# Spreading parameter, packing and first-map transfers over the DMA queues: weight loads and the expert pack stores in the norm stage, and the reduced-map loads in the gating stage

A Trainium2 kernel in raw Bass, reviewed for correctness before it was run.

## The reference

~~~python
import numpy as np
import jax
import jax.numpy as jnp
def _softmax(x, axis=-1):
    return jax.nn.softmax(x, axis=axis)
def _gelu(x):
    return jax.nn.gelu(x, approximate=True)
def _silu(x):
    return jax.nn.silu(x)
def _sigmoid(x):
    return jax.nn.sigmoid(x)
def _layernorm(x, axis=-1, eps=1e-05):
    m = jnp.mean(x, axis=axis, keepdims=True)
    v = jnp.var(x, axis=axis, keepdims=True)
    return (x - m) / jnp.sqrt(v + eps)
def _scatter_add(tgt, idx, src, axis=0):
    return tgt.at[idx].add(src)
def _segment_sum(src, seg, n):
    return jax.ops.segment_sum(src, seg, n)
kernel_name = 'mk_metaformer_d1_conv_nchw256_r4_0c400a'
def setup_inputs(seed: int=0):
    np.random.seed(seed)
    _w = jnp.asarray
    def _rec_inputs():
        import jax
        import jax.numpy as jnp
        _gk = jax.random.key(seed)
        x = -0.0003957 + 1 * jax.random.normal(jax.random.fold_in(_gk, 1), (16, 64, 56, 56), jnp.float32)
        return x
    x = _rec_inputs()
    def _L0_conv_setup():
        import jax, jax.numpy as jnp
        import numpy as np
        B, C, H, W = (16, 64, 56, 56)
        K = 7
        G = 16
        RR = 4
        CR = C // RR
        EPS = 1e-05
        key = jax.random.key(seed)
        ks = jax.random.split(key, 7)
        s1 = 1.0 / np.sqrt(C)
        s2 = 1.0 / np.sqrt(CR)
        return {'x': jax.random.normal(ks[0], (B, C, H, W), jnp.float32), 'w1': jax.random.uniform(ks[1], (CR, C), jnp.float32, -s1, s1), 'b1': jax.random.uniform(ks[2], (CR,), jnp.float32, -s1, s1), 'gamma': jnp.ones((CR,), jnp.float32), 'beta': jnp.zeros((CR,), jnp.float32), 'w2': jax.random.uniform(ks[3], (K * K * G, CR), jnp.float32, -s2, s2), 'b2': jax.random.uniform(ks[4], (K * K * G,), jnp.float32, -s2, s2)}
    _L0_conv_all = _L0_conv_setup()
    _L0_conv_in = {k: v for k, v in _L0_conv_all.items() if k in ('w1', 'b1', 'gamma', 'beta', 'w2', 'b2')}
    del _L0_conv_all
    def _L0_ffn_setup():
        import jax, jax.numpy as jnp
        import numpy as np
        TOP_K = 2
        key = jax.random.key(seed)
        ks = jax.random.split(key, 4)
        B, L, D, H, E = (8, 1024, 64, 256, 8)
        s = 0.02
        return {'x': jax.random.normal(ks[0], (B, L, D), jnp.float32), 'Wg': jax.random.normal(ks[1], (D, E), jnp.float32) * s, 'bg': jnp.zeros((E,), jnp.float32), 'W1': jax.random.normal(ks[2], (E, D, H), jnp.float32) * s, 'b1': jnp.zeros((E, H), jnp.float32), 'W2': jax.random.normal(ks[3], (E, H, D), jnp.float32) * s, 'b2': jnp.zeros((E, D), jnp.float32)}
    _L0_ffn_all = _L0_ffn_setup()
    _L0_ffn_in = {k: v for k, v in _L0_ffn_all.items() if k in ('Wg', 'bg', 'W1', 'b1', 'W2', 'b2')}
    del _L0_ffn_all
    return {'x': x, 'L0_conv_w1': _L0_conv_in['w1'], 'L0_conv_b1': _L0_conv_in['b1'], 'L0_conv_gamma': _L0_conv_in['gamma'], 'L0_conv_beta': _L0_conv_in['beta'], 'L0_conv_w2': _L0_conv_in['w2'], 'L0_conv_b2': _L0_conv_in['b2'], 'L0_ffn_Wg': _L0_ffn_in['Wg'], 'L0_ffn_bg': _L0_ffn_in['bg'], 'L0_ffn_W1': _L0_ffn_in['W1'], 'L0_ffn_b1': _L0_ffn_in['b1'], 'L0_ffn_W2': _L0_ffn_in['W2'], 'L0_ffn_b2': _L0_ffn_in['b2']}
def reference(x, L0_conv_w1, L0_conv_b1, L0_conv_gamma, L0_conv_beta, L0_conv_w2, L0_conv_b2, L0_ffn_Wg, L0_ffn_bg, L0_ffn_W1, L0_ffn_b1, L0_ffn_W2, L0_ffn_b2):
    import jax
    import jax.numpy as jnp
    def _L0_conv_ref(x, w1, b1, gamma, beta, w2, b2):
        import jax, jax.numpy as jnp
        import numpy as np
        B, C, H, W = (16, 64, 56, 56)
        K = 7
        G = 16
        RR = 4
        CR = C // RR
        EPS = 1e-05
        b, c, h, w = x.shape
        d = c // G
        r = jnp.einsum('bchw,oc->bohw', x, w1) + b1[None, :, None, None]
        mean = r.mean(axis=(0, 2, 3), keepdims=True)
        var = r.var(axis=(0, 2, 3), keepdims=True)
        r = (r - mean) * jax.lax.rsqrt(var + EPS)
        r = r * gamma[None, :, None, None] + beta[None, :, None, None]
        r = jax.nn.relu(r)
        ker = jnp.einsum('bchw,oc->bohw', r, w2) + b2[None, :, None, None]
        ker = ker.reshape(b, K, K, G, h, w).transpose(0, 3, 1, 2, 4, 5)
        ker = ker.reshape(b, G, K * K, h, w)
        p = K // 2
        xp = jnp.pad(x, ((0, 0), (0, 0), (p, p), (p, p)))
        out = jnp.zeros((b, G, d, h, w), x.dtype)
        for i in range(K):
            for j in range(K):
                xs = xp[:, :, i:i + h, j:j + w].reshape(b, G, d, h, w)
                out = out + xs * ker[:, :, i * K + j][:, :, None, :, :]
        return out.reshape(b, c, h, w)
    def _L0_ffn_ref(x, Wg, bg, W1, b1, W2, b2):
        import jax, jax.numpy as jnp
        import numpy as np
        TOP_K = 2
        B, L, D = x.shape
        E = W1.shape[0]
        xf = x.reshape(-1, D)
        gate_logits = xf @ Wg + bg
        top_w, top_i = jax.lax.top_k(gate_logits, TOP_K)
        top_w = jax.nn.softmax(top_w, axis=-1)
        w_dense = jnp.sum(jax.nn.one_hot(top_i, E, dtype=xf.dtype) * top_w[..., None], axis=1)
        out = jnp.zeros_like(xf)
        for e in range(E):
            h = jax.nn.gelu(xf @ W1[e] + b1[e], approximate=False)
            out = out + w_dense[:, e:e + 1] * (h @ W2[e] + b2[e])
        return out.reshape(B, L, D)
    def _gn(v, G=32, eps=1e-05):
        B_, C_, H_, W_ = v.shape
        g = v.reshape(B_, G, C_ // G, H_, W_)
        m = jnp.mean(g, axis=(2, 3, 4), keepdims=True)
        s = jnp.var(g, axis=(2, 3, 4), keepdims=True)
        return ((g - m) / jnp.sqrt(s + eps)).reshape(v.shape)
    def _ln_c(v, eps=1e-06):
        m = jnp.mean(v, axis=1, keepdims=True)
        s = jnp.var(v, axis=1, keepdims=True)
        return (v - m) / jnp.sqrt(s + eps)
    def _ln_t(v, eps=1e-05):
        m = jnp.mean(v, axis=-1, keepdims=True)
        s = jnp.var(v, axis=-1, keepdims=True)
        return (v - m) / jnp.sqrt(s + eps)
    def _to_tokens(v):
        B_, C_, H_, W_ = v.shape
        return v.reshape(B_, C_, H_ * W_).transpose(0, 2, 1)
    def _from_tokens(t, like):
        B_, C_, H_, W_ = like.shape
        return t.transpose(0, 2, 1).reshape(B_, C_, H_, W_)
    x = x + _L0_conv_ref(_ln_c(x), L0_conv_w1, L0_conv_b1, L0_conv_gamma, L0_conv_beta, L0_conv_w2, L0_conv_b2)
    t = _to_tokens(x)
    t = t + _L0_ffn_ref(_ln_t(t), L0_ffn_Wg, L0_ffn_bg, L0_ffn_W1, L0_ffn_b1, L0_ffn_W2, L0_ffn_b2)
    x = _from_tokens(t, x)
    return x
_drawn_inputs = setup_inputs
def setup_inputs(seed=0):
    import zlib
    import numpy as np
    out = dict(_drawn_inputs(seed))
    spreads = {'L0_conv_gamma': (1.0, 0.2),
     'L0_conv_beta': (0.0, 0.1),
     'L0_ffn_bg': (0.0, 0.496),
     'L0_ffn_b1': (0.0, 0.8),
     'L0_ffn_b2': (0.0, 0.368)}
    factors = {'L0_conv_b1': 8.0, 'L0_ffn_Wg': 2.804, 'L0_ffn_W1': 8.0, 'L0_ffn_W2': 7.475}
    for name, (base, spread) in spreads.items():
        noise = np.random.default_rng([zlib.crc32(name.encode()), seed]).standard_normal(out[name].shape)
        drawn = base * np.exp(spread * noise) if base else spread * noise
        out[name] = jnp.asarray(drawn.astype(out[name].dtype))
    for name, factor in factors.items():
        out[name] = (out[name] * factor).astype(out[name].dtype)
    return out
~~~

## The kernel before

This version passed the check below.

Parts that the change does not touch are left out, as marked.

~~~python
from contextlib import ExitStack
import concourse.bass as bass
from concourse import mybir
F32 = mybir.dt.float32
F32R = mybir.dt.float32r
I32 = mybir.dt.int32
U32 = mybir.dt.uint32
ALU = mybir.AluOpType
ACT = mybir.ActivationFunctionType
AX_X = mybir.AxisListType.X
P = 128
B, C, H, W = 16, 64, 56, 56
HW = H * W
K = 7
PAD = K // 2
G = 16
D = C // G
CR = 16
F = CR + 1
E = 8
HID = 256
HB = E * HID // P
EPS_C, EPS_BN, EPS_T = 1e-6, 1e-5, 1e-5
PARITY = 2
P8 = B // PARITY
T = 392
TR = T // W
UNIT = 2 * T
UNITS = HW // UNIT
SUB = 98
NSUB = UNIT // SUB
TOKENS = B * HW
GROUP = 7
CHUNK = GROUP * P
CHUNKS = TOKENS // CHUNK
BATCH = 2
BATCHES = CHUNKS // BATCH
BB = BATCH * GROUP
DUOS = E * (E - 1) // 2
TILE_BLOCKS = 3
TILE = TILE_BLOCKS * P
TILES = (TOKENS + DUOS * (TILE - 1)) // TILE
TABLE = 2 * P
HALF_DUOS = DUOS // 2
REGION = TOKENS + 2 * TILE
SPARE = HALF_DUOS * REGION
ROW = 80
ROW_LOW, ROW_HIGH, ROW_ID = C, C + 1, C + 2
NOWHERE = TOKENS + 1
PACK = 643
PACK_LO, PACK_W2, PACK_B1, PACK_B2 = HID, 2 * HID, 2 * HID + 2 * C, 2 * HID + 2 * C + 2
GATE_COLS = C + E
WP = 64
MROWS = 7
MF = MROWS * F
BLOCKS = H // MROWS
STRIP_BLOCKS = ((0, 1), (2,), (3,), (4,), (5,), (6, 7))
IN0 = (0, 11, 18, 25, 32, 39)
KR = (17, 16, 16, 16, 16, 17)
STRIPS = len(IN0)
KP = max(KR) * K
BAND0 = 1
TAP0 = BAND0 + 2 * MROWS - 1
TL = 40
HALF_BLOCKS = BLOCKS // 2
HALF_ROWS = H // 2
PICK0 = HALF_ROWS - 1
CH = 4
CN = D * 2 * W
STRIP_SETS = ((0, 1, 2), (5, 4, 3))
QUARTERS = ((0, 0), (0, 1), (1, 0), (1, 1))
HALF = HALF_ROWS * W
QUARTER_CHUNKS = CHUNKS // len(QUARTERS)
BAND_LEAST = [min(IN0[r] - MROWS * m for r in strips for m in STRIP_BLOCKS[r]) for strips in STRIP_SETS]
BN = MF + MROWS * F
UNITS_OF = [[(i, [(m, q) for m in STRIP_BLOCKS[r]] if len(STRIP_BLOCKS[r]) == 2
# ... lines 77 to 79 left out
NU = len(UNITS_OF[0])
LAST_UNIT = [max(u for u, (i, _) in enumerate(UNITS_OF[0]) if i == k) for k in range(len(STRIP_SETS[0]))]
XS_H = C * P8 * WP
XS_SIZE = PARITY * H * XS_H
V_J = TL * F
V_G = K * V_J
V_SIZE = G * V_G
# ... lines 87 to 101 left out
class ExpertTables:
    def __init__(self, nc, kept):
        def sb(name, shape, dt=F32):
            return kept.enter_context(nc.sbuf_tensor("moe_" + name, shape, dt))
# ... lines 106 to 120 left out
def metaformer_block(nc, x, conv_w1, conv_b1, gamma, beta, conv_w2, conv_b2,
                     wg, bg, w1, b1, w2, b2, out):
    xs = nc.dram_tensor("xs", (XS_SIZE + WP,), F32)
    rs = nc.dram_tensor("rs", (H, PARITY, CR, P8, W), F32)
    ones = nc.dram_tensor("ones_rows", (MROWS, BLOCKS * PARITY * P8 * W), F32)
    vf = nc.dram_tensor("vf", (V_SIZE,), F32)
    co = nc.dram_tensor("co", (B, C, H, W), F32)
    packs = nc.dram_tensor("packs", (E, P, PACK), F32)
    token_rows = nc.dram_tensor("token_rows", (SPARE + TILE, ROW), F32)
    tile_table = nc.dram_tensor("tile_table", (TABLE, 4), I32)
    mixed = nc.dram_tensor("mixed", (TOKENS, C), F32)
    with ExitStack() as kept:
        ident = kept.enter_context(nc.sbuf_tensor("ident", [P, P], F32))
        affine = kept.enter_context(nc.sbuf_tensor("affine", [MF, 2], F32))
        pick = kept.enter_context(nc.sbuf_tensor("pick", [MF, PICK0 + 32], F32))
# ... lines 136 to 139 left out
        base = kept.enter_context(nc.sbuf_tensor("base", [P, CHUNKS // 2, CHUNK], F32))
        expert_stage(nc, x, co, packs, token_rows, tile_table, mixed, ident, base)
        merge_stage(nc, mixed, base, ident, out)
def norm_stage(nc, x, conv_w1, conv_b1, gamma, beta, conv_w2, conv_b2, xs, rs, ones_rows, vf,
               ident, affine, pick, wg, bg, w1, b1, w2, b2, tables, packs, token_rows):
    STEPS = P8 * UNITS
    PER = 2 * UNITS
    PAIR_ROWS = H // UNITS
    GROUPS = 4
    with ExitStack() as ctx:
        def sb(name, shape, dt=F32):
            return ctx.enter_context(nc.sbuf_tensor(name, shape, dt))
        def ps(name, shape):
            return ctx.enter_context(nc.psum_tensor(name, shape, F32))
        def sem(name):
            return ctx.enter_context(nc.semaphore(name))
# ... lines 156 to 226 left out
        WEIGHTS = 2 + 8 + 2
        CLEARED = 14
        EXPERTS = 7 * 16
# ... lines 230 to 232 left out
        def _(sp):
            x_pairs = x.rearrange("(p i) c h w -> p (i c) (h w)", i=PARITY)
            def load(pair):
                if pair >= 2:
# ... lines 237 to 239 left out
            load(1)
            sp.wait_ge(cleared, 3)
            sp.dma_start(vf[:].rearrange("(p x) -> p x", p=P), zeros[:, :]).then_inc(blanks_done, 16)
            sp.dma_start(xs[XS_SIZE:XS_SIZE + WP].rearrange("(a x) -> a x", a=1),
                         zeros[0:1, 0:WP]).then_inc(blanks_done, 16)
            sp.dma_start(ones_rows.rearrange("j (x w) -> (j x) w", w=P8 * W),
                         ones[:, :]).then_inc(blanks_done, 16)
            load(2)
            load(3)
            def step(it, k):
                if isinstance(it, int) and it == 0 and k % 2 == 0:
                    load(4 + k // 2)
                j, v = before(it, k, PER, 3)
                if v % 2 == 0 or not stands(j, v, PER, STEPS):
                    return
                u = v // 2
                grp = u % 2
                sp.wait_ge(rt_done, j * UNITS + u + 1)
                for q in range(4):
                    row = PAIR_ROWS * u + TR * (q % 2)
                    dst = rs[row:row + TR, :, :, bass.ds(j * 2 + q // 2, 1), :]
                    sp.dma_start(dst.rearrange("h i c u w -> (i c) h (u w)"),
                                 rt[grp][32 * q:32 * (q + 1), :]
                                 .rearrange("c (h w) -> c h w", h=TR)).then_inc(rs_out[grp], 16)
                for i in range(PARITY):
                    sp.dma_start(xs_map[i][:, PAIR_ROWS * u:PAIR_ROWS * (u + 1), bass.ds(j * 2 * WP, 2 * WP)],
                                 xpad[u][C * i:C * (i + 1), :, :, :].rearrange("c h p w -> c h (p w)")
                                 ).then_inc(xs_out[u], 16)
            rounds(sp, STEPS, PER, 3, step)
            sp.wait_ge(experts_in, EXPERTS)
            sp.wait_ge(w_lo, 2)
            parts = packs.rearrange("e p n -> p e n")
            for at, part in ((0, w1_hi[:, :].bitcast(F32).rearrange("p (e n) -> p e n", e=E)),
                             (PACK_LO, w1_lo[:, :].bitcast(F32).rearrange("p (e n) -> p e n", e=E)),
                             (PACK_W2, w2_s[:, :, :].rearrange("p (e b) d -> p e (b d)", e=E)),
                             (PACK_B1, b1_s[:, :].rearrange("p (e b) -> p e b", e=E)),
                             (PACK_B2, b2_s[:, :].unsqueeze(2))):
                sp.dma_start(parts[:, :, at:at + part.shape[2]], part,
                             allow_slow_non_contiguous=True).then_inc(packed, 16)
            sp.wait_ge(counted, 11)
            sp.dma_start(token_rows[SPARE:, :].rearrange("(p j) c -> p j c", p=P),
                         tab.blank[:, :, :]).then_inc(packed, 16)
            sp.wait_ge(packed, 6 * 16)
            sp.wait_ge(blanks_done, 3 * 16)
            sp.wait_ge(filters_out, 2 * K * 16)
            for i in range(2):
                sp.wait_ge(rs_out[i], STEPS // 4 * 4 * 16)
            for u in range(UNITS):
                sp.wait_ge(xs_out[u], P8 // 2 * PARITY * 16)
        @block.gpsimd
        def _(pool):
            blank = [(zeros[:, :], 0.0), (ones[:, :], 1.0), (w1t[:, :], 0.0), (ident[:, :], 0.0),
                     (avg[:, :], 0.0), (spread[:, :], 0.0), (center[:, :], 0.0), (mean_col[:, :], 0.0),
                     (eps_c[:, :], EPS_C), (eps_bn[:, :], EPS_BN)]
            for i in range(PARITY):
                half = slice(C * i, C * (i + 1))
                blank += [(center[half, half], -1.0 / C), (mean_col[half, i:i + 1], 1.0 / C)]
            assert len(blank) == CLEARED
            for n, (part, value) in enumerate(blank):
                pool.memset(part, value).then_inc(cleared, 1)
                pool.wait_ge(cleared, n + 1)
            pool.affine_select(out=ident[:, :], in_=ident[:, :], compare_op=ALU.not_equal, fill=1.0,
                               base=0, pattern=[[-1, P]], channel_multiplier=1).then_inc(shaped, 1)
            pool.wait_ge(shaped, 1)
            pool.affine_select(out=center[:, :], in_=center[:, :], compare_op=ALU.not_equal,
                               fill=1.0 - 1.0 / C, base=0, pattern=[[-1, P]],
                               channel_multiplier=1).then_inc(shaped, 1)
            pool.wait_ge(shaped, 2)
            wide = spread[:, :].rearrange("p (r f) -> p r f", r=MROWS)
            pool.affine_select(out=wide, in_=wide, compare_op=ALU.not_equal, fill=1.0, base=0,
                               pattern=[[0, MROWS], [-1, F]], channel_multiplier=1).then_inc(shaped, 1)
            for n in range(P // CR):
                pool.wait_ge(shaped, 3 + n)
                pool.affine_select(out=avg[:, :], in_=avg[:, :], compare_op=ALU.not_equal,
                                   fill=CR / P, base=-CR * n, pattern=[[-1, CR]],
                                   channel_multiplier=1).then_inc(shaped, 1)
            pool.wait_ge(blanks_done, 3 * 16)
            for i in range(K):
                pool.dma_start(vf_map[:, 0:K, TAP0 + i, 0:CR], w2_map[i]).then_inc(filters_out, 16)
                pool.dma_start(vf_map[:, 0:K, TAP0 + i, CR:F], b2_map[i],
                               allow_slow_non_contiguous=True).then_inc(filters_out, 16)
            for half in range(2):
                rows = slice(C * half, C * (half + 1))
                pool.dma_start(tab.wg_raw[rows, :], wg).then_inc(experts_in, 16)
            pool.dma_start(w2_s[:, :, :], w2.rearrange("e (b p) d -> p (e b) d", p=P)).then_inc(experts_in, 16)
            pool.dma_start(b1_s[:, :], b1.rearrange("e (b p) -> p (e b)", p=P),
                          allow_slow_non_contiguous=True).then_inc(experts_in, 16)
            for half in range(2):
                pool.dma_start(b2_s[C * half:C * (half + 1), :], b2.rearrange("e d -> d e"),
                               allow_slow_non_contiguous=True).then_inc(experts_in, 16)
            pool.dma_start(tab.bg_s[:, :], bg.partition_broadcast(P)).then_inc(experts_in, 16)
            pool.memset(pick[:, :], 0.0).then_inc(pick_own, 1)
            for f in range(F):
                cols = pick[:, PICK0 + 1 - MROWS:PICK0 + 1]
                pool.wait_ge(pick_own, f + 1)
                pool.affine_select(out=cols, in_=cols, compare_op=ALU.not_equal, fill=1.0,
                                   base=-(F * (MROWS - 1) + f), pattern=[[F, MROWS]],
                                   channel_multiplier=1).then_inc(pick_own, 1)
            pool.wait_ge(pick_own, F + 1)
            center_cols = tab.gate_rhs[:, 0:C]
            consts = [(center_cols, -1.0 / C), (tab.before_p[:, :], 0.0), (tab.every_p[:, :], 1.0),
                      (tab.restart[:, :, :], 1.0), (tab.restart[:, :, 0:1], 0.0),
                      (tab.blank[:, :, :], 0.0), (tab.duo_at[:, DUOS:], float(SPARE)),
                      (tab.duo_step[:, 0:HALF_DUOS], -float(TILE)), (tab.duo_step[:, HALF_DUOS:], float(TILE))]
            consts += [(tab.steps[:, i:i + 1], float((i + 2) * (i + 3) // 2 - (i + 2))) for i in range(E - 2)]
            for n, (part, value) in enumerate(consts):
                pool.memset(part, value).then_inc(fills, 1)
                pool.wait_ge(fills, n + 1)
            done = len(consts)
            for shift in (0, C, -C):
                pool.affine_select(out=center_cols, in_=center_cols, compare_op=ALU.not_equal,
# ... lines 351 to 356 left out
            pool.iota(tab.token_id[:, :, :].rearrange("p (d u) j -> p d u j", u=2),
                      pattern=[[2 * CHUNK, CHUNKS // 2], [1, 2], [2, GROUP]], base=0,
                      channel_multiplier=2 * GROUP).then_inc(counted, 1)
            pool.iota(whole[:, :], pattern=[[1, DUOS]], base=1, channel_multiplier=0).then_inc(counted, 1)
            pool.wait_ge(counted, 2)
            pool.tensor_copy(tab.duo_no[:, :], whole[:, :]).then_inc(counted, 1)
            pool.wait_ge(counted, 3)
            for part, shift in ((slice(0, HALF_DUOS), -1.0), (slice(HALF_DUOS, DUOS), -float(HALF_DUOS))):
                pool.tensor_scalar(tab.duo_at[:, part], tab.duo_no[:, part], shift, float(REGION),
                                   ALU.add, ALU.mult).then_inc(counted, 1)
            pool.wait_ge(counted, 5)
            pool.tensor_copy(tab.duo_base[:, 0:HALF_DUOS], tab.duo_at[:, 0:HALF_DUOS]).then_inc(counted, 1)
            pool.tensor_scalar(tab.duo_base[:, HALF_DUOS:], tab.duo_at[:, HALF_DUOS:DUOS], -1.0, None,
                               ALU.add).then_inc(counted, 1)
            pool.wait_ge(counted, 7)
            pool.tensor_scalar(tab.duo_at[:, HALF_DUOS:DUOS], tab.duo_at[:, HALF_DUOS:DUOS], -float(TILE), None,
                               ALU.add).then_inc(counted, 1)
            pool.iota(whole[:, 0:E], pattern=[[-1, E]], base=E, channel_multiplier=0).then_inc(counted, 1)
            pool.iota(whole[:, E:E + 2], pattern=[[P, 2]], base=0, channel_multiplier=1).then_inc(counted, 1)
            pool.iota(tab.blank[:, :, ROW_ID:ROW_ID + 1].bitcast(I32), pattern=[[0, TILE_BLOCKS], [0, 1]],
                      base=NOWHERE, channel_multiplier=0).then_inc(counted, 1)
            pool.wait_ge(counted, 11)
            pool.tensor_copy(tab.rank[:, :], whole[:, 0:E]).then_inc(counted, 1)
            pool.tensor_copy(tab.tile_no[:, :], whole[:, E:E + 2]).then_inc(counted, 1)
            for n in range(2):
                for half in range(2):
                    pool.dma_start(w1_raw[C * half:C * (half + 1), :].rearrange("c (e n) -> c e n", e=E // 2),
                                   w1[E // 2 * n:E // 2 * (n + 1)].rearrange("e c n -> c e n")).then_inc(w1_in, 16)
                cols = slice(HB * P // 2 * n, HB * P // 2 * (n + 1))
                pool.wait_ge(w1_in, 2 * 16 * (n + 1))
                pool.tensor_copy(w1_hi[:, cols], w1_raw[:, :]).then_inc(w_hi, 1)
                pool.wait_ge(w_hi, n + 1)
                pool.tensor_tensor(w1_lo[:, cols], w1_raw[:, :], w1_hi[:, cols].bitcast(F32),
                                   ALU.subtract).then_inc(w_lo, 1)
                pool.wait_ge(w_lo, n + 1)
        @block.scalar
        def _(act):
            act.wait_ge(cleared, 3)
            for i in range(PARITY):
                act.dma_start(w1t[C * i:C * (i + 1), CR * i:CR * (i + 1)],
                              conv_w1.rearrange("o c -> c o"), allow_slow_non_contiguous=True).then_inc(weights_in, 16)
            for n in range(P // CR):
                act.dma_start(b1c[CR * n:CR * (n + 1), :],
                              conv_b1.rearrange("(c u) -> c u", u=1)).then_inc(weights_in, 16)
            act.dma_start(gb[:, 0:1], gamma.rearrange("(c u) -> c u", u=1)).then_inc(weights_in, 16)
            act.dma_start(gb[:, 1:2], beta.rearrange("(c u) -> c u", u=1)).then_inc(weights_in, 16)
            act.wait_ge(cleared, CLEARED)
            def center_and_square(it, k):
                n = it * PER + k
                act.wait_ge(centered, n + 1)
                wait_count(act, normed, n - 3)
                nc.scalar.activation(cen[k % 4][:, :, :], cen_ps[k % 2][:, :, 0:T],
                                     ACT.Copy).then_inc(cen_out, 1)
                wait_count(act, var_done, n - 1)
                act.wait_ge(cen_out, n + 1)
                nc.scalar.activation(sq[k % 2][:, :, :], cen[k % 4][:, :, :],
                                     ACT.Square).then_inc(squared, 1)
            def deviation(it, k):
                n = it * PER + k
                act.wait_ge(var_done, n + 1)
                wait_count(act, rstd_own, n)
                nc.scalar.activation(std[:, :, :], var_ps[0:SUB, 0:2 * NSUB]
                                     .rearrange("p (s i) -> p s i", i=2), ACT.Sqrt,
                                     bias=eps_c[0:SUB, :]).then_inc(std_done, 1)
            def r_tiles(it, k):
# ... lines 422 to 424 left out
                count = it * GROUPS + k // 2
                if isinstance(it, int) and it * PER + k == 1:
                    act.wait_ge(weights_in, WEIGHTS * 16)
                act.wait_ge(r_done, it * PER + k + 1)
                wait_count(act, rs_out[grp], (it * 2 + k // 4) * 4 * 16)
                wait_count(act, stats_done, count - 1)
                nc.scalar.activation(rt[grp][:, :], r_ps[:, 0:T], ACT.Identity,
                                     bias=b1c[:, :]).then_inc(rt_done, 1)
            def step(it, k):
                if stands(it, k, PER, STEPS):
# ... lines 435 to 443 left out
            nc.scalar.activation(chan[:, 3:4], chan[:, 2:3], ACT.Sqrt,
                                 bias=eps_bn[0:CR, :]).then_inc(bn_sqrt, 1)
        @block.tensor
        def _(pe):
            pe.wait_ge(shaped, 2)
            pe.wait_ge(cleared, CLEARED)
            def center_unit(it, k):
                n = it * PER + k
# ... lines 452 to 480 left out
            def reduce_channels(it, k):
                n = it * PER + k
                if isinstance(it, int) and n == 0:
                    pe.wait_ge(weights_in, WEIGHTS * 16)
                pe.wait_ge(normed, n + 1)
                if k % 2 == 0:
# ... lines 487 to 505 left out
            rounds(pe, STEPS, PER, 3, step)
            pe.wait_ge(shaped, 3 + P // CR)
            pe.wait_ge(bn_own, 3)
            nc.tensor.matmul(var_ps[0:CR, 64:66], avg[:, :], mv[:, :], start=True,
                             stop=True).then_inc(bn_pe, 1)
            pe.wait_ge(bn_own, 10)
            nc.tensor.matmul(var_ps[0:MF, 128:130], spread[:, :], ab[:, :], start=True,
                             stop=True).then_inc(bn_pe, 1)
        @block.vector
        def _(dve):
# ... lines 516 to 527 left out
            def normalise(it, k):
                n = it * PER + k
                dve.wait_ge(wide_done, n + 1)
                if k % 2 == 0:
                    wait_count(dve, xs_out[k // 2], it * PARITY * 16)
                nc.vector.tensor_tensor(
                    xpad[k // 2][:, :, k % 2, PAD:PAD + W].rearrange("p (a r) w -> p a r w", a=2),
# ... lines 535 to 561 left out
            dve.wait_ge(bn_pe, 1)
            nc.vector.tensor_copy(chan[:, 0:2], var_ps[0:CR, 64:66]).then_inc(bn_own, 1)
            dve.wait_ge(bn_own, 4)
            nc.vector.tensor_tensor(chan[:, 4:5], chan[:, 0:1], chan[:, 0:1], ALU.mult).then_inc(bn_own, 1)
# ... lines 566 to 572 left out
            dve.wait_ge(bn_own, 8)
            dve.wait_ge(weights_in, WEIGHTS * 16)
            nc.vector.tensor_tensor(ab[0:CR, 0:1], gb[:, 0:1], chan[:, 4:5], ALU.mult).then_inc(bn_own, 1)
            dve.wait_ge(bn_own, 9)
            nc.vector.tensor_tensor(chan[:, 5:6], chan[:, 0:1], ab[0:CR, 0:1], ALU.mult).then_inc(bn_sqrt, 1)
            dve.wait_ge(bn_sqrt, 3)
            nc.vector.tensor_tensor(ab[0:CR, 1:2], gb[:, 1:2], chan[:, 5:6], ALU.subtract).then_inc(bn_own, 1)
            dve.wait_ge(bn_pe, 2)
            nc.vector.tensor_copy(affine[:, :], var_ps[0:MF, 128:130]).then_inc(bn_own, 1)
            dve.wait_ge(bn_own, 11)
def pieces(n):
# ... lines 584 to 593 left out
def conv_gate_stage(nc, x, xs, rs, ones_rows, vf, co, affine, pick, tables, token_rows, tile_table):
    XN = D * P8 * WP
    XR, PR, BR, XC, SQ, RR = 8, 6, 3, 3, 2, 3
    GS = len(STRIP_SETS[0])
    tab = tables
    with ExitStack() as ctx:
        def sb(name, shape, dt=F32):
            return ctx.enter_context(nc.sbuf_tensor(name, shape, dt))
        def sem(name):
            return ctx.enter_context(nc.semaphore(name))
# ... lines 604 to 612 left out
        z_ps = [ctx.enter_context(nc.psum_tensor(f"z_ps{i}", [P, 2, 512], F32)) for i in range(3)]
        o_ps = ctx.enter_context(nc.psum_tensor("o_ps", [P, 512], F32))
        u_ps = ctx.enter_context(nc.psum_tensor("u_ps", [P, 512], F32))
# ... lines 616 to 703 left out
        BATCH_OPS = 31
        STEPS = len(QUARTERS) * G
# ... lines 706 to 713 left out
        R_PARTS = ((0, 2, 0), (2, 4, 0), (0, 4, 1), (4, 8, 0), (4, 8, 1))
        R_STEPS = (0, 0, 4, 9, 25)
        R_NEED = (0, 0, G, 2 * G, 3 * G)
# ... lines 717 to 723 left out
        LAST = max(place_at) + 1
        block = ctx.enter_context(nc.Block())
        @block.sync
        def _(sp):
# ... lines 728 to 735 left out
            def load_maps(t, i):
                n = GS * t + i
                slot, r = n % XR, strip_of(t, i)
                if n >= XR:
# ... lines 740 to 742 left out
                    else:
                        sp.wait_ge(z_done, NU * was + LAST_UNIT[kind] + 1)
                par, g, top = quarter_of(t)[1], t % G, IN0[r]
                base = (par * H + top) * XS_H + g * XN
                sp.dma_start(xq[slot][0:16 * K, :],
                             bass.AP(xs, base, [[XS_H, 16], [1, K], [1, XN]])).then_inc(x_in[slot], 16)
# ... lines 749 to 751 left out
            def store(t):
# ... lines 753 to 755 left out
                for q in range(CH):
                    for i in range(2):
                        dst = co[2 * (2 * q + i) + par, D * g:D * (g + 1), HALF_ROWS * s:HALF_ROWS * (s + 1), :]
                        sp.dma_start(dst.rearrange("d h w -> h d w"),
                                     ob[t % 2][32 * q:32 * q + HALF_ROWS, :]
                                     .rearrange("p (d i w) -> p d i w", d=D, i=2)[:, :, i, :]).then_inc(ob_out[t % 2], 16)
            def load_r(part):
                first_block, end, i = R_PARTS[part]
                for j in range(MROWS):
                    top = MROWS * first_block + MROWS - 1 - j
                    sp.dma_start(r_all[F * j:F * j + CR, first_block:end, i, :],
                                 rs[top:MROWS * end:MROWS, i].rearrange("b f p w -> f b (p w)")
                                 ).then_inc(r_in[part], 16)
                sp.dma_start(r_all[CR:MF:F, first_block:end, i, :],
                             ones_rows.rearrange("j (b i x) -> j b i x", b=BLOCKS, i=PARITY)[:, first_block:end, i]
                             ).then_inc(r_in[part], 16)
            def load_chunk(n):
                if n % QUARTER_CHUNKS == 0:
                    for i in range(2):
                        sp.wait_ge(ob_out[i], (n // QUARTER_CHUNKS + 1) * G // 2 * 2 * CH * 16)
                if n >= XC:
                    sp.wait_ge(unit_done, n - XC + 1)
                for img, at, to, size in pieces(n):
                    for lot, part in enumerate((x, co)):
                        sp.dma_start(xc[n % XC][C * lot:C * (lot + 1), to:to + size],
                                     part[img].rearrange("c h w -> c (h w)")[:, at:at + size]
                                     ).then_inc(xc_in[n % XC], 16)
            def load_step(t):
                load_band(t)
                for i in range(GS):
                    load_maps(t, i)
                    for part in range(len(R_PARTS)):
                        if R_STEPS[part] == t and i == min(part, 1):
                            load_r(part)
            load_step(0)
            for t in range(LAST):
                if t + 1 < STEPS:
                    load_step(t + 1)
                if 0 <= t - 2 < STEPS:
                    store(t - 2)
                if t in chunk_at:
                    load_chunk(chunk_at[t])
            sp.wait_ge(table_done, 1)
            sp.dma_start(tile_table[:, :].rearrange("(j p) c -> p j c", p=P),
                         table_i[:, :, :]).then_inc(table_out, 16)
            sp.wait_ge(tail_done, 1)
            for d in range(HALF_DUOS):
                row = sp.value_load(tail_i[0:1, d:d + 1], min_val=0, max_val=SPARE - TILE)
                sp.dma_start(token_rows[bass.ds(row, TILE), :].rearrange("(p j) c -> p j c", p=P),
                             tab.blank[:, :, :]).then_inc(tails_out[0], 16)
            sp.wait_ge(table_out, 16)
            sp.wait_ge(tails_out[0], HALF_DUOS * 16)
        @block.gpsimd
        def _(pool):
            for i in range(RR):
                pool.memset(rows[i][:, :, :], 0.0).then_inc(set_up, 1)
            for b in range(BATCHES):
                pool.wait_ge(placed, b + 1)
                for j in range(BB):
                    pool.indirect_dma_start(
                        out=token_rows[:, :],
                        out_offset=bass.IndirectOffsetOnAxis(ap=index[b % RR][:, j:j + 1], axis=0),
                        in_=rows[b % RR][:, j, :], in_offset=None).then_inc(rows_out[b % RR], 16)
            for i in range(RR):
                pool.wait_ge(rows_out[i], len(range(i, BATCHES, RR)) * BB * 16)
        @block.scalar
        def _(act):
            def split_band(t):
                act.wait_ge(band_in[t % BR], (t // BR + 1) * 16)
                if t >= 2:
                    act.wait_ge(z_done, NU * (t - 2) + LAST_UNIT[0] + 1)
                nc.scalar.activation(band_hi[t % 2][:, :], band[t % BR][:, :], ACT.Copy).then_inc(b_hi, 1)
            def split_maps(t):
# ... lines 829 to 833 left out
            def relu(part):
                first_block, end, i = R_PARTS[part]
                act.wait_ge(r_in[part], (MROWS + 1) * 16)
                now = r_all[:, first_block:end, i, :]
                nc.scalar.activation(now, now, ACT.Relu, scale=affine[:, 0:1],
                                     bias=affine[:, 1:2]).then_inc(r_ready, 1)
# ... lines 840 to 843 left out
            def take_unit(n):
                b, k = divmod(n, BATCH)
                now = u_ps[:, 0:GROUP * GATE_COLS].rearrange("p (j c) -> p j c", c=GATE_COLS)
                act.wait_ge(unit_done, n + 1)
                if k == 0 and b >= RR:
                    act.wait_ge(rows_out[b % RR], b // RR * BB * 16)
                nc.scalar.activation(rows[b % RR][:, GROUP * k:GROUP * (k + 1), 0:C], now[:, :, 0:C],
# ... lines 851 to 890 left out
            for d in range(HALF_DUOS, DUOS):
                row = act.value_load(tail_i[0:1, d:d + 1], min_val=0, max_val=SPARE - TILE)
                act.dma_start(token_rows[bass.ds(row, TILE), :].rearrange("(p j) c -> p j c", p=P),
                              tab.blank[:, :, :]).then_inc(tails_out[1], 16)
            act.wait_ge(tails_out[1], (DUOS - HALF_DUOS) * 16)
        @block.tensor
        def _(pe):
# ... lines 898 to 951 left out
            def counts(b):
# ... lines 953 to 956 left out
                nc.tensor.matmul(u_ps[:, 64:64 + DUOS], tab.every_p[:, :], last, start=True,
                                 stop=True).then_inc(counted, 1)
            for h in range(2):
                half_rows = slice(C * h, C * (h + 1))
# ... lines 961 to 979 left out
        def _(dve):
# ... lines 981 to 1049 left out
            def number_duo(b):
                base = b * BATCH_OPS
                dve.wait_ge(own, base + 13)
                nc.vector.tensor_tensor(upper[:, :], best1[:, :], best2[:, :], ALU.max).then_inc(own, 1)
                nc.vector.tensor_tensor(lower[:, :], best1[:, :], best2[:, :], ALU.min).then_inc(own, 1)
                nc.vector.tensor_tensor(side[:, :], best1[:, :], best2[:, :], ALU.is_gt).then_inc(own, 1)
                dve.wait_ge(own, base + 16)
# ... lines 1057 to 1063 left out
            def scan(b):
# ... lines 1065 to 1070 left out
                if b >= 1:
                    dve.wait_ge(counted, b)
                for part, op in ((slice(0, HALF_DUOS), ALU.add), (slice(HALF_DUOS, DUOS), ALU.subtract)):
                    flat = [a[:, part, :].rearrange("p d j -> p (d j)") for a in (upto, tab.restart, hot)]
# ... lines 1075 to 1089 left out
            def places(b):
                base = b * BATCH_OPS
                dve.wait_ge(counted, b + 1)
                nc.vector.tensor_tensor(start[:, :], u_ps[:, 0:DUOS], running[:, :], ALU.add).then_inc(own, 1)
                dve.wait_ge(own, base + 26)
# ... lines 1095 to 1098 left out
                nc.vector.tensor_tensor(upto[:, :, :], upto[:, :, :],
                                        start[:, :].unsqueeze(2).broadcast_to([P, DUOS, BB]), ALU.add).then_inc(own, 1)
                dve.wait_ge(own, base + 29)
                nc.vector.tensor_tensor(upto[:, :, :], upto[:, :, :], hot[:, :, :], ALU.mult).then_inc(own, 1)
# ... lines 1103 to 1116 left out
            for t in range(LAST):
                if t in R_NEED:
                    dve.wait_ge(r_ready, max(part for part in range(len(R_PARTS)) if R_NEED[part] == t) + 1)
                for u in range(NU):
                    if t < STEPS:
# ... lines 1122 to 1164 left out
            nc.vector.tensor_tensor(passed[:, :, :], tab.tile_no[:, :].unsqueeze(2).broadcast_to([P, 2, DUOS]),
                                    ends[:, :].unsqueeze(1).broadcast_to([P, 2, DUOS]), ALU.is_ge).then_inc(tab_own, 1)
            dve.wait_ge(tab_own, 10)
            nc.vector.tensor_tensor(begin[:, :], begin[:, :], tab.duo_step[:, :], ALU.mult).then_inc(tab_own, 1)
# ... lines 1169 to 1175 left out
            nc.vector.tensor_tensor(jumped[:, :, :], passed[:, :, :],
                                    skip[:, :].unsqueeze(1).broadcast_to([P, 2, DUOS]), ALU.mult).then_inc(tab_own, 1)
            dve.wait_ge(tab_own, 16)
            nc.vector.tensor_tensor(over[:, :, :], duo_of[:, :].unsqueeze(2).broadcast_to([P, 2, E - 2]),
# ... lines 1180 to 1208 left out
def expert_stage(nc, x, co, packs, token_rows, tile_table, mixed, ident, base):
    XT, WT, HT, PT = 9, 6, 4, 4
    N = TILE
    BLK = HID // P
    DUAL = CHUNKS // 2
    CT = 3
    sum_at = {5 * d + 4: d for d in range(DUAL)}
    with ExitStack() as ctx:
        def sb(name, shape, dt=F32):
            return ctx.enter_context(nc.sbuf_tensor("exp_" + name, shape, dt))
        def ps(name, shape):
            return ctx.enter_context(nc.psum_tensor("exp_" + name, shape, F32))
        def sem(name):
            return ctx.enter_context(nc.semaphore("exp_" + name))
# ... lines 1223 to 1257 left out
        def _(sp):
# ... lines 1259 to 1276 left out
            def load_base(d):
                if d >= CT:
                    sp.wait_ge(base_done, d - CT + 1)
                for h in range(2):
                    lanes = slice(C * h, C * (h + 1))
                    for img, at, to, size in pieces(2 * d + h):
                        sp.dma_start(base[lanes, d, to:to + size],
                                     x[img].rearrange("c h w -> c (h w)")[:, at:at + size]).then_inc(base_in, 16)
                        sp.dma_start(conv[d % CT][lanes, to:to + size],
                                     co[img].rearrange("c h w -> c (h w)")[:, at:at + size]
# ... lines 1287 to 1298 left out
        def _(pool):
# ... lines 1300 to 1308 left out
            for i in range(3):
                pool.wait_ge(mix_out[i], len(range(i, TILES, 3)) * TILE_BLOCKS * 16)
        @block.scalar
        def _(act):
# ... lines 1313 to 1317 left out
            def gelu(t, hb):
# ... lines 1319 to 1323 left out
                nc.scalar.activation(hid[n % 8][:, :], h_ps[n % HT][:, 0:N], ACT.Gelu,
                                     bias=pack[t % WT][:, e, PACK_B1 + blk:PACK_B1 + blk + 1]).then_inc(gelu_done, 1)
            def first(t):
                act.wait_ge(y_done, t + 1)
                if t >= 2:
                    act.wait_ge(back, t - 1)
                nc.scalar.activation(ysb[t % 2][0:C, :], y_ps[t % 2][0:C, 0:N], ACT.Identity,
                                     bias=pack[t % WT][0:C, 0, PACK_B2:PACK_B2 + 1]).then_inc(first_out, 1)
            for t in range(3):
                take_high(t)
# ... lines 1334 to 1449 left out
def merge_stage(nc, mixed, base, ident, out):
    DUAL = CHUNKS // 2
    RING = 4
    with ExitStack() as ctx:
        def sb(name, shape, dt=F32):
            return ctx.enter_context(nc.sbuf_tensor("merge_" + name, shape, dt))
        def sem(name):
            return ctx.enter_context(nc.semaphore("merge_" + name))
        yt = [sb(f"yt{i}", [P, GROUP, 2 * C]) for i in range(RING)]
        res = [sb(f"res{i}", [P, CHUNK]) for i in range(RING)]
        o_ps = [ctx.enter_context(nc.psum_tensor(f"merge_ps{i}", [P, 1024], F32)) for i in range(2)]
# ... lines 1461 to 1507 left out
_INS = ["x", "L0_conv_w1", "L0_conv_b1", "L0_conv_gamma", "L0_conv_beta", "L0_conv_w2", "L0_conv_b2",
        "L0_ffn_Wg", "L0_ffn_bg", "L0_ffn_W1", "L0_ffn_b1", "L0_ffn_W2", "L0_ffn_b2"]
_OUTS = [((B, C, H, W), "float32")]
def kernel(**inputs):
# ... lines 1512 to 1517 left out
    for name in _INS:
        a = _np.ascontiguousarray(inputs[name])
        arrays[f"in_{name}_dram"] = a
        args.append(nc.dram_tensor(f"in_{name}_dram", a.shape, _mybir.dt.from_np(a.dtype), kind="ExternalInput").ap())
    for i, (shape, dtype) in enumerate(_OUTS):
        dt = _mybir.dt.from_np(_np.dtype(dtype))
        args.append(nc.dram_tensor(f"out_{i}_dram", shape, dt, kind="ExternalOutput").ap())
# ... lines 1525 to 1528 left out
~~~

## The change

The change takes transfers off the two queues that gate the critical path. In the norm stage the small convolution weights now load from the GpSimd queue, and the expert packs and blank spare rows are stored from GpSimd once it has split the weights. In the conv-gate stage the first two parts of the reduced map load from GpSimd at once, so that SyncE begins with bands and strips. SyncE still loads the later parts, after the strips of their step.

~~~diff
--- before.py
+++ after.py
@@ -265,22 +265,8 @@
                     sp.dma_start(xs_map[i][:, PAIR_ROWS * u:PAIR_ROWS * (u + 1), bass.ds(j * 2 * WP, 2 * WP)],
                                  xpad[u][C * i:C * (i + 1), :, :, :].rearrange("c h p w -> c h (p w)")
                                  ).then_inc(xs_out[u], 16)
             rounds(sp, STEPS, PER, 3, step)
-            sp.wait_ge(experts_in, EXPERTS)
-            sp.wait_ge(w_lo, 2)
-            parts = packs.rearrange("e p n -> p e n")
-            for at, part in ((0, w1_hi[:, :].bitcast(F32).rearrange("p (e n) -> p e n", e=E)),
-                             (PACK_LO, w1_lo[:, :].bitcast(F32).rearrange("p (e n) -> p e n", e=E)),
-                             (PACK_W2, w2_s[:, :, :].rearrange("p (e b) d -> p e (b d)", e=E)),
-                             (PACK_B1, b1_s[:, :].rearrange("p (e b) -> p e b", e=E)),
-                             (PACK_B2, b2_s[:, :].unsqueeze(2))):
-                sp.dma_start(parts[:, :, at:at + part.shape[2]], part,
-                             allow_slow_non_contiguous=True).then_inc(packed, 16)
-            sp.wait_ge(counted, 11)
-            sp.dma_start(token_rows[SPARE:, :].rearrange("(p j) c -> p j c", p=P),
-                         tab.blank[:, :, :]).then_inc(packed, 16)
-            sp.wait_ge(packed, 6 * 16)
             sp.wait_ge(blanks_done, 3 * 16)
             sp.wait_ge(filters_out, 2 * K * 16)
             for i in range(2):
                 sp.wait_ge(rs_out[i], STEPS // 4 * 4 * 16)
@@ -304,8 +290,16 @@
             pool.affine_select(out=center[:, :], in_=center[:, :], compare_op=ALU.not_equal,
                                fill=1.0 - 1.0 / C, base=0, pattern=[[-1, P]],
                                channel_multiplier=1).then_inc(shaped, 1)
             pool.wait_ge(shaped, 2)
+            for i in range(PARITY):
+                pool.dma_start(w1t[C * i:C * (i + 1), CR * i:CR * (i + 1)],
+                              conv_w1.rearrange("o c -> c o"), allow_slow_non_contiguous=True).then_inc(weights_in, 16)
+            for n in range(P // CR):
+                pool.dma_start(b1c[CR * n:CR * (n + 1), :],
+                              conv_b1.rearrange("(c u) -> c u", u=1)).then_inc(weights_in, 16)
+            pool.dma_start(gb[:, 0:1], gamma.rearrange("(c u) -> c u", u=1)).then_inc(weights_in, 16)
+            pool.dma_start(gb[:, 1:2], beta.rearrange("(c u) -> c u", u=1)).then_inc(weights_in, 16)
             wide = spread[:, :].rearrange("p (r f) -> p r f", r=MROWS)
             pool.affine_select(out=wide, in_=wide, compare_op=ALU.not_equal, fill=1.0, base=0,
                                pattern=[[0, MROWS], [-1, F]], channel_multiplier=1).then_inc(shaped, 1)
             for n in range(P // CR):
@@ -388,19 +382,23 @@
                 pool.wait_ge(w_hi, n + 1)
                 pool.tensor_tensor(w1_lo[:, cols], w1_raw[:, :], w1_hi[:, cols].bitcast(F32),
                                    ALU.subtract).then_inc(w_lo, 1)
                 pool.wait_ge(w_lo, n + 1)
+            pool.wait_ge(experts_in, EXPERTS)
+            parts = packs.rearrange("e p n -> p e n")
+            for at, part in ((0, w1_hi[:, :].bitcast(F32).rearrange("p (e n) -> p e n", e=E)),
+                             (PACK_LO, w1_lo[:, :].bitcast(F32).rearrange("p (e n) -> p e n", e=E)),
+                             (PACK_W2, w2_s[:, :, :].rearrange("p (e b) d -> p e (b d)", e=E)),
+                             (PACK_B1, b1_s[:, :].rearrange("p (e b) -> p e b", e=E)),
+                             (PACK_B2, b2_s[:, :].unsqueeze(2))):
+                pool.dma_start(parts[:, :, at:at + part.shape[2]], part,
+                             allow_slow_non_contiguous=True).then_inc(packed, 16)
+            pool.wait_ge(counted, 11)
+            pool.dma_start(token_rows[SPARE:, :].rearrange("(p j) c -> p j c", p=P),
+                         tab.blank[:, :, :]).then_inc(packed, 16)
+            pool.wait_ge(packed, 6 * 16)
         @block.scalar
         def _(act):
-            act.wait_ge(cleared, 3)
-            for i in range(PARITY):
-                act.dma_start(w1t[C * i:C * (i + 1), CR * i:CR * (i + 1)],
-                              conv_w1.rearrange("o c -> c o"), allow_slow_non_contiguous=True).then_inc(weights_in, 16)
-            for n in range(P // CR):
-                act.dma_start(b1c[CR * n:CR * (n + 1), :],
-                              conv_b1.rearrange("(c u) -> c u", u=1)).then_inc(weights_in, 16)
-            act.dma_start(gb[:, 0:1], gamma.rearrange("(c u) -> c u", u=1)).then_inc(weights_in, 16)
-            act.dma_start(gb[:, 1:2], beta.rearrange("(c u) -> c u", u=1)).then_inc(weights_in, 16)
             act.wait_ge(cleared, CLEARED)
             def center_and_square(it, k):
                 n = it * PER + k
                 act.wait_ge(centered, n + 1)
@@ -783,11 +781,11 @@
             def load_step(t):
                 load_band(t)
                 for i in range(GS):
                     load_maps(t, i)
-                    for part in range(len(R_PARTS)):
-                        if R_STEPS[part] == t and i == min(part, 1):
-                            load_r(part)
+                for part in range(2, len(R_PARTS)):
+                    if R_STEPS[part] == t:
+                        load_r(part)
             load_step(0)
             for t in range(LAST):
                 if t + 1 < STEPS:
                     load_step(t + 1)
@@ -806,8 +804,20 @@
             sp.wait_ge(table_out, 16)
             sp.wait_ge(tails_out[0], HALF_DUOS * 16)
         @block.gpsimd
         def _(pool):
+            def load_r(part):
+                first_block, end, i = R_PARTS[part]
+                for j in range(MROWS):
+                    top = MROWS * first_block + MROWS - 1 - j
+                    pool.dma_start(r_all[F * j:F * j + CR, first_block:end, i, :],
+                                 rs[top:MROWS * end:MROWS, i].rearrange("b f p w -> f b (p w)")
+                                 ).then_inc(r_in[part], 16)
+                pool.dma_start(r_all[CR:MF:F, first_block:end, i, :],
+                             ones_rows.rearrange("j (b i x) -> j b i x", b=BLOCKS, i=PARITY)[:, first_block:end, i]
+                             ).then_inc(r_in[part], 16)
+            for part in range(2):
+                load_r(part)
             for i in range(RR):
                 pool.memset(rows[i][:, :, :], 0.0).then_inc(set_up, 1)
             for b in range(BATCHES):
                 pool.wait_ge(placed, b + 1)
~~~

## The check

The check is the build for the chip, then a run in the instruction-level simulator with its race detector on. The run must end, and the outputs must be finite and agree with the reference within bounds. The ways it can end:

A. it passes
B. a data race: two accesses to the same memory (SBUF, PSUM or DRAM) that nothing orders, a PSUM bank conflict among them
C. a semaphore race: a wait that different increments can meet, or an increment or clear that is not ordered with a wait and can change what the wait sees
D. deadlock or hang: instructions wait on each other for ever, whether the build finds the cycle, the simulator stops, or the run times out
E. NaN or inf turns up in an output or on the way
F. wrong values: finite, but they differ from the reference by more than the check allows
G. a read of memory that was never written or still holds another tile's data, or an access out of bounds
H. the build refuses the kernel: no space, an operand or instruction that the hardware rules do not allow, or a check of the builder such as low-precision accumulation
I. the chip stops the program with an error

## The review, before the run

**Packs and spare rows, now stored by GpSimd.** Five stores read `w1_hi`, `w1_lo`, `w2_s`, `b1_s` and `b2_s`; a sixth reads `tab.blank`.
- `w1_hi` and `w1_lo` are written by GpSimd itself. The split loop ends each trip with `pool.wait_ge(w_lo, n + 1)`, so `w_lo` is 2 before the stores. The dropped SyncE wait on `w_lo` is therefore covered.
- `w2_s`, `b1_s` and `b2_s` come from DMAs that count on `experts_in`: 2 for `wg`, 1 for `w2`, 1 for `b1`, 2 for `b2`, 1 for `bg`. That is 7 × 16, equal to `EXPERTS`, and the wait moved along with the stores.
- `tab.blank` is filled by a memset waited through `fills`, and its id column by the eleventh `counted` increment. `pool.wait_ge(counted, 11)` stands before the store.
- The pack columns 0, 256, 512, 640 and 642 have widths 256, 256, 128, 2 and 1. They fill 643 without overlap.
- Six stores give 96 on `packed`, and `pool.wait_ge(packed, 6 * 16)` drains them before the block ends. The expert stage and the later scatter into `token_rows` therefore find them landed.

**Convolution weights.** GpSimd has waited for all 14 `cleared` increments before these DMAs, so the memset of `w1t` is finished; ScalarE formerly waited for 3.
- `weights_in` still receives 2 + 8 + 2 = 12 increments of 16. TensorE, ScalarE and VectorE each wait for the full 192, so no partial count is ambiguous.
- GpSimd never waits on `weights_in`, but the three readers do, so these DMAs are complete before the SBUF is used again.
- No loop is closed. GpSimd reaches the loads after waits on its own `cleared` and `shaped` only.

**Reduced map, parts 0 and 1.** The sources `rs` and `ones_rows` are written in the previous block. SyncE still ends that block by waiting on `rs_out` and `blanks_done`.
- The hand-over between blocks was already relied on: ScalarE reads `affine`, which VectorE wrote in the earlier block.
- Each part still issues `MROWS` + 1 = 8 DMAs on its own `r_in[part]`, and `relu` waits for `(MROWS + 1) * 16`.
- Slices of `r_all` are unchanged and disjoint across parts. GpSimd's following memsets touch `rows`, not `r_all`.
- `R_PARTS` is in the enclosing scope. SyncE keeps its own `load_r` for `range(2, 5)`, so every part is loaded exactly once.

**Later parts on SyncE.** Parts 2, 3 and 4 now follow `load_maps(t, 2)` instead of `load_maps(t, 1)`.
- With `XR` = 8 and three strips per step, the last strip at t = 4 is n = 14, which reuses the slot of n = 6, in step 2. At t = 9 it is n = 29 and 21, in step 7. At t = 25 it is n = 77 and 69, in step 23.
- The parts are needed at steps 16, 32 and 48, so those slot waits do not depend on the part being loaded.
- The place of `relu` in ScalarE's stream is not shown. It would have to precede work for step 2 to form a cycle with part 2, which is unlikely.

**Queue legality.** None of the moved DMAs casts: the pack sources `w1_hi` and `w1_lo` are bitcast to F32 and the others ran on hardware queues before.
- Element-wise patterns with `allow_slow_non_contiguous` already ran on GpSimd for `b1` and `b2`.
- Each pack store makes about 1,024 row descriptors, below the roughly 2,048 of the existing `w2_s` load. The Trainium skill's "Debugging Trainium Hangs" page names descriptor overflow on this queue as a hang cause; these sizes do not exceed what already passed.
- `r_all[CR:MF:F, ...]` steps 17 partitions in dim 0, which a DMA pattern can carry; SyncE used the same form.

**Uninitialised reads and numerics.** The same bytes reach the same tiles before the same waits. No arithmetic changes.

The place that deserves the least trust is the move of the part loads behind the third strip, because ScalarE's schedule for `relu` is out of view. Next is the GpSimd queue's acceptance of the stepped `r_all` pattern.

Chances: A 89%, B 3%, C 1%, D 3%, E 0.5%, F 1%, G 0.5%, H 1.5%, I 0.5%.
Forecast: A.

## The result

The version passed the check. It also gave the right result on a Trainium2 chip.

## Which parts matter

Each of these was run through the same check:

- the change without its part at lines 269 to 282 (from `sp.wait_ge(experts_in, EXPERTS)`) of the kernel before: failed with a data race ("RaceCondition: Single-core race (core 0) / WRITE(packs) without proper synchronization with prior op WRITE(packs) that updates packed to 16, but this WRITE only waited on packed >= 0. Both are SDMA packets (numbered per (queue, engine) ring, over the whole run, in the order their producers registered them): prior is packets on SWDGE queue 0 (qPoolDynamic) engines 0,1,2,3,4,5,6,7,8,9,10,11,12,13,14,15 (#37 on engine 0); current is packets on HWDGE queue of SP (qSPDynamicHW) engines 0,1,2,3,4,5,6,7,8,9,10,11,12,13,14,15 (#107 on engine 0): different DMA qu")
- the change without its part at lines 308 to 308 (from `wide = spread[:, :].rearrange("p (r f) -> p r f", r=MROWS)`) of the kernel before: deadlocked ("DeadlockException: Deadlock detected! / simulate(): machine quiescent with 7 timeline(s) still parked — deadlock: /   core 0 I-1353: parked on SemWait { wait: SyncWait { sync_type: semaphore, id: 115, ant_name: Some("wide_done"), wait_mode: sem_ge_imm, wait_value: Some(2), wait_reg: None }, receive_overhead_ns: 7 }")
- the change without its part at lines 392 to 402 (from `@block.scalar`) of the kernel before: failed with a data race ("RaceCondition: Single-core race (core 0) / WRITE(w1t) without proper synchronization with prior op WRITE(w1t) that updates weights_in to 16, but this WRITE only waited on weights_in >= 0. Both are SDMA packets (numbered per (queue, engine) ring, over the whole run, in the order their producers registered them): prior is packets on HWDGE queue of Activation (qActDynamicHW) engines 0,1,2,3,4,5,6,7,8,9,10,11,12,13,14,15 (#0 on engine 0); current is packets on SWDGE queue 0 (qPoolDynamic) engines 0,1,2,3,4,5,6,7,8,9,10,11,12,13,14,15 (#0 on engine 0): differ")

## Why

**Pack stores have one issuer.** The run that left SyncE's block of stores in place failed with a race between two writes of `packs`. The earlier was on `qPoolDynamic`, the later on `qSPDynamicHW`, and the later had waited only on `packed >= 0`. So GpSimd's new stores and SyncE's deletion belong together: program order on one queue does not order the other, and equal bytes do not excuse it. A copy left behind was the slip to avoid here.

**What orders the pack sources.** GpSimd writes `w1_hi` and `w1_lo` itself and waits `pool.wait_ge(w_lo, n + 1)` on each of two trips, so `w_lo` is 2 before the first store. The DMA-loaded sources are covered by `pool.wait_ge(experts_in, EXPERTS)`: two `wg`, one `w2`, one `b1`, two `b2` and one `bg` make 7 × 16 = 112. `tab.blank` is covered by the `fills` waits and `pool.wait_ge(counted, 11)`. The final `pool.wait_ge(packed, 6 * 16)` drains five pack stores and one spare-row store. Dropping any of these waits was not run.

**Convolution weights.** `weights_in` must reach 12 × 16 = 192 from exactly one set of loads.
- With ScalarE's loads left in, the run raced on `w1t`: a write on `qActDynamicHW` against one on `qPoolDynamic`.
- With GpSimd's loads left out, no load remained. TensorE's `pe.wait_ge(weights_in, WEIGHTS * 16)`, met at `n == 0` in `reduce_channels`, could not be satisfied. The deadlock report names a wait for `wide_done` to reach 2, the value of `dve.wait_ge(wide_done, n + 1)` at n = 1. That VectorE is waiting downstream of the stuck TensorE is an inference, since the increments of `wide_done` are not printed.

In the passing version GpSimd reaches these loads after waiting for all 14 `cleared` increments and for `shaped` 2, all its own. The memset of `w1t` is therefore complete, and no wait in front of the loads depends on an engine that needs the weights.

**Reduced map.** Parts 0 and 1 are issued by GpSimd before any wait in its block. SyncE's loop starts at part 2, so each part has one issuer. Each part still makes `MROWS` + 1 = 8 increments of 16 on its own `r_in[part]`, matching `act.wait_ge(r_in[part], (MROWS + 1) * 16)`. The sources `rs` and `ones_rows` are drained by SyncE's `rs_out` and `blanks_done` waits at the end of the earlier block. A loop left at `range(len(R_PARTS))` would have loaded parts 0 and 1 twice. By analogy with the two race reports that should fail the same way; not run.

**Later parts.** They now follow `load_maps(t, 2)`. Strips 14, 29 and 77 reuse the slots of strips 6, 21 and 69, from steps 2, 7 and 23, while the parts are needed at steps 16, 32 and 48. The passing run shows that no cycle arises.

**Not settled.** No run isolates the reduced-map move or the added GpSimd stores. Whether the change saves time is not shown.

## On a chip

The Trainium skill's "Debugging Trainium Hangs" page lists too many descriptors for the SBUF carveout on the Pool queue as a hang cause, and this change adds many transfers to that queue; whether the simulator models that limit is not shown. The version also gave the right result on a Trainium2 chip, so the limit was not fatal there; how near it came is not shown.

## The review in hindsight

The forecast was right. The deciding steps were checking that each source of the moved stores kept a wait on the new queue ("That is 7 × 16, equal to `EXPERTS`, and the wait moved along with the stores") and recounting `weights_in` as 12 increments of 16. The part-removal runs bear on the same two moves, though not on the source waits: a second issuer races, and for the weights no issuer deadlocks.

The review said outright that every reduced-map part "is loaded exactly once", but for the packs and weights it left the single issuer implicit in the counts. On those two moves, a duplicate write is what two of the three runs caught.

It compared each pack store with the existing `w2_s` load one at a time, and did not add up the five pack stores that GpSimd issues back to back. The statement "these sizes do not exceed what already passed" was checked per transfer.

## What to carry to other kernels

When DMAs move from one issuing engine to another, check that the old issue is gone and the new one is present: a copy on both queues raced here even though both wrote the same data, and weight loads on neither left a wait that could not be met. Move every wait that guards the sources or the destination, or find one on the new engine that covers it, and recount increments against the full total its readers expect. Check also that the new engine reaches the DMA without waiting on anything that depends on it.
